# Routed-expert block loop: separate block tables with batched register loads, expert padding shared between two DMA queues, and a reordered VectorE block step

A Trainium2 kernel in raw Bass, reviewed for correctness before it was run.

## The reference

~~~python
import numpy as np
import jax
import jax.numpy as jnp
def _softmax(x, axis=-1):
    return jax.nn.softmax(x, axis=axis)
def _gelu(x):
    return jax.nn.gelu(x, approximate=True)
def _silu(x):
    return jax.nn.silu(x)
def _sigmoid(x):
    return jax.nn.sigmoid(x)
def _layernorm(x, axis=-1, eps=1e-05):
    m = jnp.mean(x, axis=axis, keepdims=True)
    v = jnp.var(x, axis=axis, keepdims=True)
    return (x - m) / jnp.sqrt(v + eps)
def _scatter_add(tgt, idx, src, axis=0):
    return tgt.at[idx].add(src)
def _segment_sum(src, seg, n):
    return jax.ops.segment_sum(src, seg, n)
kernel_name = 'mk_flamingo_gated_d1_seqx_r8_82ab09'
def setup_inputs(seed: int=0):
    np.random.seed(seed)
    _w = jnp.asarray
    def _rec_inputs():
        import jax
        import jax.numpy as jnp
        _rk = jax.random.key(seed)
        x = 7.22e-05 + 1 * jax.random.normal(jax.random.fold_in(_rk, 1), (8, 128, 256), jnp.float32)
        _lenS = 128 - jax.random.randint(jax.random.fold_in(_rk, 7), (8,), 0, max(1, 128 // 4) + 1, jnp.int32)
        _lenS2 = 128 - jax.random.randint(jax.random.fold_in(_rk, 8), (8,), 0, max(1, 128 // 4) + 1, jnp.int32)
        _ctx_2048P = jax.random.normal(jax.random.fold_in(_rk, 11), (8, 16, 256), jnp.float32)
        _ctx_2048c = jax.random.dirichlet(jax.random.fold_in(_rk, 511), 0.3 * jnp.ones((16,), jnp.float32), (8, 128))
        _ctx_2048t = jnp.einsum('bsk,bkd->bsd', _ctx_2048c, _ctx_2048P)
        _ctx_2048t = _ctx_2048t * jax.lax.rsqrt(jnp.mean(jnp.square(_ctx_2048t)) + 1e-12) * 0.953939
        ctx_2048 = 4.13588e-05 + 0.999923 * (_ctx_2048t + 0.3 * jax.random.normal(jax.random.fold_in(_rk, 611), (8, 128, 256), jnp.float32))
        _g = jax.random.normal(jax.random.fold_in(_rk, 9001), (2, 1), jnp.float32)
        _g = jnp.sign(_g) * jnp.maximum(jnp.abs(_g), 1.0) + (_g == 0) * 1.0
        g_xattn = _g[0]
        g_ffn = _g[1]
        return (x, ctx_2048, g_xattn, g_ffn)
    x, ctx_2048, g_xattn, g_ffn = _rec_inputs()
    def _L0_xattn_setup():
        import jax, jax.numpy as jnp
        import numpy as np
        N_HEADS = 16
        K_CH = 128 // N_HEADS
        SCALE = 1.0 / np.sqrt(K_CH)
        key = jax.random.key(seed)
        ks = jax.random.split(key, 10)
        B, C, T = (4, 128, 256)
        Cout = 128
        xavier = lambda k, o, i: jax.random.uniform(k, (o, i), jnp.float32, -1.0, 1.0) * np.sqrt(6.0 / (o + i))
        return {'x': jax.random.normal(ks[0], (B, C, T), jnp.float32), 'c': jax.random.normal(ks[1], (B, C, T), jnp.float32), 'Wq': xavier(ks[2], C, C), 'bq': jnp.zeros((C,), jnp.float32), 'Wk': xavier(ks[3], C, C), 'bk': jnp.zeros((C,), jnp.float32), 'Wv': xavier(ks[4], C, C), 'bv': jnp.zeros((C,), jnp.float32), 'Wo': xavier(ks[5], Cout, C), 'bo': jnp.zeros((Cout,), jnp.float32)}
    _L0_xattn_all = _L0_xattn_setup()
    _L0_xattn_in = {k: v for k, v in _L0_xattn_all.items() if k in ('Wq', 'bq', 'Wk', 'bk', 'Wv', 'bv', 'Wo', 'bo')}
    del _L0_xattn_all
    def _L0_ffn_setup():
        import jax, jax.numpy as jnp
        import numpy as np
        H = 256
        M = 176
        E = 32
        TOPK = 6
        G = 8
        TOPK_G = 4
        SH = 2
        B, S = (1, 128)
        key = jax.random.key(seed)
        ks = jax.random.split(key, 9)
        sc = 0.02
        return {'x': jax.random.normal(ks[0], (B, S, H), dtype=jnp.float32), 'w_router': jax.random.normal(ks[1], (H, E), dtype=jnp.float32) * sc, 'corr_bias': jax.random.normal(ks[2], (E,), dtype=jnp.float32) * 0.1, 'gate_w': jax.random.normal(ks[3], (E, H, M), dtype=jnp.float32) * sc, 'up_w': jax.random.normal(ks[4], (E, H, M), dtype=jnp.float32) * sc, 'down_w': jax.random.normal(ks[5], (E, M, H), dtype=jnp.float32) * sc, 'sh_gate_w': jax.random.normal(ks[6], (H, M * SH), dtype=jnp.float32) * sc, 'sh_up_w': jax.random.normal(ks[7], (H, M * SH), dtype=jnp.float32) * sc, 'sh_down_w': jax.random.normal(ks[8], (M * SH, H), dtype=jnp.float32) * sc}
    _L0_ffn_all = _L0_ffn_setup()
    _L0_ffn_in = {k: v for k, v in _L0_ffn_all.items() if k in ('w_router', 'corr_bias', 'gate_w', 'up_w', 'down_w', 'sh_gate_w', 'sh_up_w', 'sh_down_w')}
    del _L0_ffn_all
    return {'x': x, 'ctx_2048': ctx_2048, 'g_xattn': g_xattn, 'g_ffn': g_ffn, 'L0_xattn_Wq': _L0_xattn_in['Wq'], 'L0_xattn_bq': _L0_xattn_in['bq'], 'L0_xattn_Wk': _L0_xattn_in['Wk'], 'L0_xattn_bk': _L0_xattn_in['bk'], 'L0_xattn_Wv': _L0_xattn_in['Wv'], 'L0_xattn_bv': _L0_xattn_in['bv'], 'L0_xattn_Wo': _L0_xattn_in['Wo'], 'L0_xattn_bo': _L0_xattn_in['bo'], 'L0_ffn_w_router': _L0_ffn_in['w_router'], 'L0_ffn_corr_bias': _L0_ffn_in['corr_bias'], 'L0_ffn_gate_w': _L0_ffn_in['gate_w'], 'L0_ffn_up_w': _L0_ffn_in['up_w'], 'L0_ffn_down_w': _L0_ffn_in['down_w'], 'L0_ffn_sh_gate_w': _L0_ffn_in['sh_gate_w'], 'L0_ffn_sh_up_w': _L0_ffn_in['sh_up_w'], 'L0_ffn_sh_down_w': _L0_ffn_in['sh_down_w']}
def reference(x, ctx_2048, g_xattn, g_ffn, L0_xattn_Wq, L0_xattn_bq, L0_xattn_Wk, L0_xattn_bk, L0_xattn_Wv, L0_xattn_bv, L0_xattn_Wo, L0_xattn_bo, L0_ffn_w_router, L0_ffn_corr_bias, L0_ffn_gate_w, L0_ffn_up_w, L0_ffn_down_w, L0_ffn_sh_gate_w, L0_ffn_sh_up_w, L0_ffn_sh_down_w):
    import jax
    import jax.numpy as jnp
    def _L0_xattn_ref(x, c, Wq, bq, Wk, bk, Wv, bv, Wo, bo):
        import jax, jax.numpy as jnp
        import numpy as np
        N_HEADS = 16
        K_CH = 128 // N_HEADS
        SCALE = 1.0 / np.sqrt(K_CH)
        B, C, T = x.shape
        H, K = (N_HEADS, K_CH)
        q = jnp.einsum('oc,bct->bot', Wq, x) + bq[None, :, None]
        k = jnp.einsum('oc,bct->bot', Wk, c) + bk[None, :, None]
        v = jnp.einsum('oc,bct->bot', Wv, c) + bv[None, :, None]
        q = q.reshape(B, H, K, T)
        k = k.reshape(B, H, K, -1)
        v = v.reshape(B, H, K, -1)
        scores = jnp.einsum('bhkt,bhks->bhts', q, k) * SCALE
        p = jax.nn.softmax(scores, axis=-1)
        out = jnp.einsum('bhts,bhks->bhkt', p, v)
        out = out.reshape(B, H * K, T)
        return jnp.einsum('oc,bct->bot', Wo, out) + bo[None, :, None]
    def _L0_ffn_ref(x, w_router, corr_bias, gate_w, up_w, down_w, sh_gate_w, sh_up_w, sh_down_w):
        import jax, jax.numpy as jnp
        import numpy as np
        H = 256
        M = 176
        E = 32
        TOPK = 6
        G = 8
        TOPK_G = 4
        SH = 2
        B, S = (1, 128)
        b, s, h = x.shape
        xf = x.reshape(-1, h)
        T = xf.shape[0]
        logits = xf @ w_router
        scores = jax.nn.sigmoid(logits)
        sfc = scores + corr_bias
        grp = sfc.reshape(T, G, E // G)
        top2, _ = jax.lax.top_k(grp, 2)
        group_scores = top2.sum(-1)
        _, gidx = jax.lax.top_k(group_scores, TOPK_G)
        group_mask = jax.nn.one_hot(gidx, G, dtype=jnp.float32).sum(axis=1) > 0
        score_mask = jnp.repeat(group_mask, E // G, axis=1)
        masked = jnp.where(score_mask, sfc, -jnp.inf)
        _, topk_idx = jax.lax.top_k(masked, TOPK)
        topk_w = jnp.take_along_axis(scores, topk_idx, axis=1)
        combine = jnp.zeros((T, E), dtype=x.dtype).at[jnp.arange(T)[:, None], topk_idx].add(topk_w)
        g = jnp.einsum('th,ehm->etm', xf, gate_w)
        u = jnp.einsum('th,ehm->etm', xf, up_w)
        eo = jnp.einsum('etm,emh->eth', jax.nn.silu(g) * u, down_w)
        routed = jnp.einsum('te,eth->th', combine, eo)
        shared = jax.nn.silu(xf @ sh_gate_w) * (xf @ sh_up_w) @ sh_down_w
        return (routed + shared).reshape(b, s, h)
    x = x + jnp.tanh(g_xattn[0]) * _L0_xattn_ref(_layernorm(x, axis=-1), ctx_2048, L0_xattn_Wq, L0_xattn_bq, L0_xattn_Wk, L0_xattn_bk, L0_xattn_Wv, L0_xattn_bv, L0_xattn_Wo, L0_xattn_bo)
    x = x + jnp.tanh(g_ffn[0]) * _L0_ffn_ref(_layernorm(x, axis=-1), L0_ffn_w_router, L0_ffn_corr_bias, L0_ffn_gate_w, L0_ffn_up_w, L0_ffn_down_w, L0_ffn_sh_gate_w, L0_ffn_sh_up_w, L0_ffn_sh_down_w)
    return x
_drawn_inputs = setup_inputs
def setup_inputs(seed=0):
    import zlib
    import numpy as np
    out = dict(_drawn_inputs(seed))
    spreads = {'L0_xattn_bq': (0.0, 0.378),
     'L0_xattn_bk': (0.0, 0.8),
     'L0_xattn_bv': (0.0, 0.1),
     'L0_xattn_bo': (0.0, 0.1)}
    factors = {'L0_ffn_w_router': 4.539,
     'L0_ffn_corr_bias': 3.857,
     'L0_ffn_gate_w': 3.242,
     'L0_ffn_up_w': 3.207,
     'L0_ffn_down_w': 3.216,
     'L0_ffn_sh_gate_w': 3.19,
     'L0_ffn_sh_up_w': 3.124,
     'L0_ffn_sh_down_w': 3.137}
    for name, (base, spread) in spreads.items():
        noise = np.random.default_rng([zlib.crc32(name.encode()), seed]).standard_normal(out[name].shape)
        drawn = base * np.exp(spread * noise) if base else spread * noise
        out[name] = jnp.asarray(drawn.astype(out[name].dtype))
    for name, factor in factors.items():
        out[name] = (out[name] * factor).astype(out[name].dtype)
    return out
~~~

## The kernel before

This version passed the check below.

Parts that the change does not touch are left out, as marked.

~~~python
from contextlib import ExitStack
import concourse.bass as bass
from concourse import mybir
F32 = mybir.dt.float32
F16 = mybir.dt.float16
I32 = mybir.dt.int32
U32 = mybir.dt.uint32
ALU = mybir.AluOpType
ACT = mybir.ActivationFunctionType
AXX = mybir.AxisListType.X
B, C, T = 8, 128, 256
NH, KC = 16, 8
NG, NJ = 4, 4
NE, M = 32, 176
MH = M // 2
KT = T // 128
GROUPS, TOPG, TOPK = 8, 4, 6
SCALE = float(KC) ** -0.5
EPS = 1e-5
WS = 64.0
ROW = 3 * KC
ROUTE_STEPS = 29
DISPATCH_STEPS = 4
N = B * C
CAP = N + 128
SPARE = NE * CAP
NB = (N * TOPK + NE * 127) // 128
PAY = T + 1 + NE
WB = 4
WR = 8
WW = KT * 2 * 2 * M
WD = 2 * 2 * T
WX = WW + WD
LOADS_AT, ROW_AT, PLACE_AT, EXPERT_AT, COLS = 0, 1, 2, 4, 5
TABLE_STEPS = 12
PACK_AT = ["A1", "A3", "A5", "A7"]
RANK_AT, COUNT_AT, TABLE_AT = 0, 2, 5
RING = 3
NP = 4
TURNS = ["A0", "A1", "B0", "WO", "A2", "RK", "B1", "PROJ", "A3", "B2", "A4", "B3", "XT", "A5", "B4",
         "QS", "KS", "A6", "A7", "B5", "LG", "NMT", "B6", "B7"]
DVE_TURNS = ["next x", "A0", "A1", "residual", "A2", "places", "weights0", "A3", "norm", "A4", "split", "A5", "row",
             "weights1", "A6", "A7", "maxima", "weights2", "route", "weights3", "out"]
USES = [len(TURNS[s::RING]) for s in range(RING)]
def slot(job):
    return TURNS.index(job) % RING
def use(job, n):
    return USES[slot(job)] * n + TURNS.index(job) // RING
def build(nc, x, ctx_in, g_xattn, g_ffn, Wq, bq, Wk, bk, Wv, bv, Wo, bo, w_router, corr_bias,
          gate_w, up_w, down_w, sh_gate_w, sh_up_w, sh_down_w, out):
    with ExitStack() as stack:
        def sb(name, shape, dt=F32):
            return stack.enter_context(nc.sbuf_tensor(name, shape, dt))
        def sem(name):
            return stack.enter_context(nc.semaphore(name))
# ... lines 56 to 95 left out
        Pb = wide[:, 2 * half_wide:].rearrange("p (n g t) -> p n g t", n=NP, g=NG)
        ring_w = wide[:, 0:WR * WX // 2].bitcast(F16)
        rD = sb("rD", [128, T])
        on = sb("on", [128, T])
# ... lines 100 to 122 left out
        emsum = sb("emsum", [128, NE], F16)
        counting = sb("counting", [128, 2 * (NE + 1) + (B + 1) + 8 * NE], I32)
        counts = sb("counts", [128, 2 * (NE + 1) + (B + 1) + 8 * NE])
        first_row = counts[:, 0:NE]
        pad_row = counts[:, NE + 1:2 * NE + 2]
        number = counts[:, 2 * NE + 2:2 * NE + 3 + B]
        full = counts[:, 2 * NE + 3 + B:].rearrange("p (e k) -> p e k", k=8)
        dp = sb("dp", [128, 3, NE])
        place = sb("place", [128, 2, TOPK], U32)
        pad_place = sb("pad_place", [128, NE], U32)
        filling = sb("filling", [128, PAY])
        tb = sb("tb", [128, 4, NE])
        over = sb("over", [128, NE, 8])
        cols = sb("cols", [128, 9])
        delta = sb("delta", [128, 2, NE])
        table = sb("table", [1, 128, COLS], I32)
        blocks_to = sb("blocks_to", [1, NE], I32)
        wraw = sb("wraw", [128, 2, KT, 2, M])
        draw = sb("draw", [MH, 2, 2, T])
        pk = sb("pk", [128, 2, WX], F16)
        W = pk[:, :, 0:WW].rearrange("p b (k a m) -> p b k a m", k=KT, a=2)
        D = pk[0:MH, :, WW:WX].rearrange("p b (c a n) -> p b c a n", c=2, a=2)
        sg = sb("sg", [128, 2, M])
        h = sb("h", [128, 2, M])
        hT = sb("hT", [MH, 2, 2, 2, 128], F16)
        acc = sb("acc", [128, B, T])
        acc1 = vM[:, :, :, :, :].rearrange("p a b c d -> p (a b c d)").rearrange("p (b t) -> p b t", b=B)
        bx = sb("bx", [128, WB, PAY])
        bid = sb("bid", [128, WB], U32)
        ident16 = sb("ident16", [128, 128], F16)
        bxT = sb("bxT", [128, 2, 2, KT, 128], F16)
        bsg = sb("bsg", [128, 2, M])
        bh = sb("bh", [128, 2, M])
        bhT = sb("bhT", [MH, 2, 2, 2, 128], F16)
        by = sb("by", [128, WB, T])
        tick = sb("tick", [128, 2])
        XS = nc.dram_tensor("rows_by_expert", (SPARE + 128, PAY), F32).ap()
        PACK = nc.dram_tensor("split_weights", (NE, 128, WX), F16).ap()
        SUM = [nc.dram_tensor(f"routed_sum{i}", (N + 128, T), F32).ap() for i in range(2)]
        ps = stack.enter_context(nc.psum_tensor("ps", [128, 8, 512], F32))
        def ring(job):
            s = slot(job)
            return ps[:, 2 * s:2 * s + 2, :].rearrange("p a b -> p (a b)")
        def od(par):
            return ps[:, 6 + par, :]
        filled = [sem(f"ring_filled{s}") for s in range(RING)]
        emptied = [sem(f"ring_emptied{s}") for s in range(RING)]
# ... lines 170 to 209 left out
        hT_filled = sem("hT_filled")
        hT_hi = sem("hT_hi")
        hT_lo = sem("hT_lo")
        y_done = sem("y_done")
        acc_done = sem("acc_done")
        fin_done = sem("fin_done")
        dp_step = sem("dp_step")
        sent = [sem("sent0"), sem("sent1")]
        pads_sent = sem("pads_sent")
        zeroed = sem("zeroed")
        rank7_filled = sem("rank7_filled")
        counts_filled = sem("counts_filled")
        tb_step = sem("tb_step")
        table_filled = sem("table_filled")
        table_ready = sem("table_ready")
        bx_in = [sem(f"bx_in{j}") for j in range(WB)]
        stored = sem("stored")
        experts_in = sem("experts_in")
        bhT_hi = sem("bhT_hi")
        bid_done = sem("bid_done")
        bxT_filled = sem("bxT_filled")
        bxT_done = sem("bxT_done")
        bgu_done = sem("bgu_done")
        bsilu_done = sem("bsilu_done")
        bh_done = sem("bh_done")
        bhT_filled = sem("bhT_filled")
        bhT_done = sem("bhT_done")
        by_filled = sem("by_filled")
        by_done = sem("by_done")
# ... lines 239 to 247 left out
        block = stack.enter_context(nc.Block())
        def wait_filled(eng, job, n):
            eng.wait_ge(filled[slot(job)], use(job, n) + 1)
        def wait_emptied(eng, job, n):
            eng.wait_ge(emptied[slot(job)], use(job, n) + 1)
        def link(eng, semaphore, base, count):
            done = [0]
            def step(instruction):
                done[0] += 1
                assert done[0] <= count
                instruction.then_inc(semaphore, 1)
                eng.wait_ge(semaphore, base + done[0])
            return step
        def periods(eng, period):
            period(0, 0)
            period(1, 1)
            period(2, 2)
            with eng.Fori(0, 2) as t:
                period(3, t * 2 + 3)
                period(4, t * 2 + 4)
            period(7, 7)
            period(8, 8)
            period(9, 9)
        def blocks(eng, step):
            first = 2 * WB - 1
            rounds = (NB - (WB - 1) - first) // WB
            for b in range(first):
                step(b, b % WB)
            with eng.Fori(0, rounds) as t:
                for u in range(WB):
                    step(t * WB + (first + u), (first + u) % WB)
            for b in range(first + WB * rounds, NB + 2):
                step(b, b % WB)
        def since(b, k):
            return not isinstance(b, int) or b >= k
        def until(b):
            return not isinstance(b, int) or b < NB
        def has(kind, job):
            if job[0] == "A" or job == "NMT":
                return kind < B
            if job[0] == "B":
                return 1 <= kind <= B
            if job in ("PROJ", "QS", "KS"):
                return kind < B - 1
            return kind >= (3 if job == "RK" else 2)
        @block.sync
        def _(sp):
# ... lines 295 to 313 left out
            def period(kind, n):
                if kind >= B:
                    return
                for i in range(4):
                    r = n * 4 + i
# ... lines 319 to 330 left out
            def fetch_expert(e, u):
                sp.dma_start(ring_w[:, WX * u:WX * u + WX], PACK[e]).then_inc(experts_in, 16)
            for e in range(WR):
                if e >= 1:
                    sp.wait_ge(experts_in, 16 * e)
                fetch_expert(e, e)
            sp.wait_ge(table_ready, 1)
            with sp.Fori(0, NE // WR - 1) as t:
                for u in range(WR):
                    last_block = sp.value_load(blocks_to[0:1, bass.ds(t * WR + u, 1)], min_val=1, max_val=NB + 1)
                    sp.wait_ge(experts_in, t * (16 * WR) + 16 * (u + WR))
                    sp.wait_ge(by_filled, last_block)
                    fetch_expert(t * WR + (WR + u), u)
            for i in range(2):
                sp.wait_ge(added[i], 16 * ((NB + 1 - i) // 2))
                sp.dma_start((acc, acc1)[i][:, :, :], SUM[i][0:N].rearrange("(b p) t -> p b t", p=128)).then_inc(sums_in, 16)
            for b in range(B):
# ... lines 348 to 351 left out
        def _(pool):
# ... lines 353 to 384 left out
            pool.wait_ge(setup_done, 2)
            nc.gpsimd.dma_start(XS[SPARE:SPARE + 128], filling[:, :]).then_inc(sent[0], 16)
            nc.gpsimd.dma_start(SUM[0][N:N + 128, 0:T], filling[:, 0:T]).then_inc(sent[1], 16)
            pool.wait_ge(qkv0_ready, 3)
            split_low(0)
# ... lines 390 to 429 left out
            def send(c, par):
                pool.wait_ge(dp_step, DISPATCH_STEPS * (c + 1) + 1)
                pool.wait_ge(send_tick, c + 1)
                nc.gpsimd.tensor_tensor(tick[:, 0:1], zeros[:, 0:1], zeros[:, 0:1], ALU.add).then_inc(send_tick, 1)
                for k in range(TOPK):
                    nc.gpsimd.indirect_dma_start(XS, bass.IndirectOffsetOnAxis(ap=place[:, par, k:k + 1], axis=0),
                                                 pay[:, par, :], None).then_inc(sent[par], 16)
            periods(pool, period)
            send(B - 1, (B - 1) % 2)
            pool.wait_ge(tb_step, 1)
            for e in range(NE):
                nc.gpsimd.indirect_dma_start(XS, bass.IndirectOffsetOnAxis(ap=pad_place[:, e:e + 1], axis=0),
                                             filling[:, :], None).then_inc(pads_sent, 16)
            def add_block(b, j):
                if not until(b):
                    return
                buf = j % 2
                pool.wait_ge(by_done, b + 1)
                pool.wait_ge(bid_done, b + 1)
                if since(b, 2):
                    pool.wait_ge(added[buf], (b - buf) * 8)
                pool.wait_ge(add_tick, b)
                nc.gpsimd.tensor_tensor(tick[:, 1:2], zeros[:, 0:1], zeros[:, 0:1], ALU.add).then_inc(add_tick, 1)
                nc.gpsimd.indirect_dma_start(SUM[buf], bass.IndirectOffsetOnAxis(ap=bid[:, j:j + 1], axis=0),
                                             by[:, j, :], None, compute_op=ALU.add).then_inc(added[buf], 16)
            pool.wait_ge(zeroed, 16 * 3)
            pool.wait_ge(sent[1], 16)
            blocks(pool, add_block)
        @block.scalar
        def _(act):
# ... lines 460 to 481 left out
            def mask_k(par):
                for g in range(NG):
                    rows = slice(32 * g, 32 * g + 32)
                    act.activation(kM[rows, par, :, g, :], kS[rows, par, :, :], ACT.Copy).then_inc(k_masked, 1)
            def exps(u, b, n, kind):
                wait_filled(act, f"B{u}", n)
                if not (kind == 1 and u < NP):
                    act.wait_ge(p_used, 8 * b + u - NP + 1)
                act.activation(Pb[:, u % NP, :, :], ring(f"B{u}").rearrange("p (g t) -> p g t", g=NG), ACT.Exp,
# ... lines 491 to 504 left out
            def period(kind, n):
                par = kind % 2
                c = n - 2
                for job in TURNS:
                    if job in PACK_AT[:4 if kind < B else 2 if kind == B else 0]:
                        i = PACK_AT.index(job)
                        scale_weights(n * 4 + i, i % 2)
                    if not has(kind, job):
                        continue
                    if job[0] == "B":
# ... lines 515 to 553 left out
            def high(i, buf, fresh=False):
                act.wait_ge(hT_filled, i + 1)
                if not fresh:
                    act.wait_ge(y_done, i - 1)
                act.activation(hT[:, buf, 0, :, :], ps[0:MH, 2 + buf, 0:256].rearrange("p (c t) -> p c t", c=2),
                               ACT.Copy).then_inc(hT_hi, 1)
            for i in range(2 * B):
                buf = i % 2
                act.wait_ge(gu_done, i + 1)
                if i >= 2:
                    act.wait_ge(h_done, i - 1)
                act.activation(sg[:, buf, :], ps[:, buf, 0:M], ACT.Silu, scale=1.0 / WS).then_inc(silu_done, 1)
                if i >= 1:
                    high(i - 1, 1 - buf, i < 3)
            high(2 * B - 1, 1)
            def fetch(b, j):
                if not until(b):
                    return
                r = nc.values_load(table[0:1, bass.ds(b, 1), ROW_AT:ROW_AT + 1].rearrange("p a b -> p (a b)"),
                                   engines=[mybir.EngineType.Activation], min_val=0, max_val=SPARE,
                                   skip_runtime_bounds_check_because="the table's making takes the minimum with SPARE")
                if since(b, WB):
                    act.wait_ge(bh_done, b - WB + 1)
                act.dma_start(bx[:, j, :], XS[bass.ds(r, 128)]).then_inc(bx_in[j], 16)
            def keep_xT(b, buf):
                if not until(b):
                    return
                loads = act.value_load(table[0:1, bass.ds(b, 1), LOADS_AT:LOADS_AT + 1].rearrange("p a b -> p (a b)"),
                                       min_val=16, max_val=16 * NE)
                act.wait_ge(experts_in, loads)
                act.wait_ge(bxT_filled, b + 1)
                if since(b, 2):
                    act.wait_ge(bgu_done, b - 1)
                act.activation(bxT[:, buf, :, :, :],
                               ps[:, 6 + buf, :].bitcast(F16)[:, 0:512].rearrange("p (a k t) -> p a k t", a=2, k=KT),
                               ACT.Copy).then_inc(bxT_done, 1)
            def step(b, j):
                buf = j % 2
                keep_xT(b + 1, 1 - buf)
                if until(b):
                    act.wait_ge(bgu_done, b + 1)
                    if since(b, 2):
                        act.wait_ge(bh_done, b - 1)
                    act.activation(bsg[:, buf, :], ps[:, buf, 0:M], ACT.Silu, scale=1.0 / WS).then_inc(bsilu_done, 1)
                fetch(b + WB - 1, (j + WB - 1) % WB)
                if since(b, 1) and until(b - 1):
                    act.wait_ge(bhT_filled, b)
                    if since(b, 3):
                        act.wait_ge(by_filled, b - 1)
                    act.activation(bhT[:, 1 - buf, 0, :, :], ps[0:MH, 3 - buf, 0:256].rearrange("p (c t) -> p c t", c=2),
                                   ACT.Copy).then_inc(bhT_hi, 1)
            for par in range(2):
                act.wait_ge(sent[par], 16 * TOPK * B // 2 + 16)
            act.wait_ge(pads_sent, 16 * NE)
            act.wait_ge(table_ready, 1)
            for b in range(WB - 1):
                fetch(b, b)
            keep_xT(0, 0)
            blocks(act, step)
        @block.tensor
        def _(pe):
            def take(job, n, first=False):
                before = use(job, n)
                if not (isinstance(before, int) and before == 0):
                    pe.wait_ge(emptied[slot(job)], before)
            pe.wait_ge(consts_in, 16 * 12)
            pe.wait_ge(pool_setup, 1)
            for i in range(4):
# ... lines 622 to 669 left out
            def weigh(u, n, kind, par):
# ... lines 671 to 677 left out
                for g in range(NG):
                    rows = slice(32 * g, 32 * g + 32)
                    pe.matmul(od(par)[rows, 0:T], vM[:, par, sc, J, rows], Pb[:, u % NP, g, :],
                              start=(u == 0), stop=(u == 7), skip_group_check=True, tile_position=(0, 32 * g))
                    last = pe.matmul(od(par)[rows, T:2 * T], onesM[:, J, rows], Pb[:, u % NP, g, :],
# ... lines 683 to 739 left out
            def gate_up(i, k, par, fresh):
                buf = k % 2
                if not fresh:
                    pe.wait_ge(h_done, i - 1)
                n = 0
                for kt in range(KT):
                    for a, w in ((0, 0), (0, 1), (1, 0)):
                        last = pe.matmul(ps[:, buf, 0:2 * M], xT[:, k, kt, a, :], W[:, par, kt, w, :],
                                         start=(n == 0), stop=(n == 5))
                        n += 1
                last.then_inc(gu_done, 1)
            def turn(i, buf, fresh):
                pe.wait_ge(h_done, i + 1)
                if not fresh:
                    pe.wait_ge(hT_lo, i - 1)
                for c in range(2):
                    last = pe.transpose(ps[0:MH, 2 + buf, 128 * c:128 * c + 128], h[:, buf, MH * c:MH * c + MH],
                                        ident[:, :])
                last.then_inc(hT_filled, 1)
            def down(i, buf, par, fresh):
                pe.wait_ge(hT_lo, i + 1)
                if not fresh:
                    pe.wait_ge(acc_done, i - 1 + B)
                n = 0
                for c in range(2):
                    for a, w in ((0, 0), (0, 1), (1, 0)):
                        last = pe.matmul(ps[:, 4 + buf, 0:T], hT[:, buf, a, c, :], D[:, par, c, w, :],
                                         start=(n == 0), stop=(n == 5))
                        n += 1
# ... lines 769 to 772 left out
            for i in range(2 * B + 2):
# ... lines 774 to 787 left out
                if i == TABLE_AT:
                    pe.wait_ge(tb_step, TABLE_STEPS)
                    for k in range(3):
                        last = pe.matmul(od(0)[0:1, 128 * k:128 * k + 128], cols[:, 6 + k:7 + k],
                                         ident[:, :], start=True, stop=True)
                    last.then_inc(table_filled, 1)
            def turn_x(b, j):
                if not until(b):
                    return
                buf = j % 2
                pe.wait_ge(bx_in[j], (b - j) * 4 + 16)
                for k in range(2 * KT):
                    part = slice(128 * k, 128 * k + 128)
                    last = pe.transpose(ps[:, 6 + buf, :].bitcast(F16)[:, part], bx[:, j, 0:T].bitcast(F16)[:, part],
                                        ident16[:, :])
                last.then_inc(bxT_filled, 1)
            def step(b, j):
                buf = j % 2
                turn_x(b + 1, (j + 1) % WB)
                place_2, place_0 = nc.values_load_multi_w_load_instructions(
                    table[0:1, bass.ds(b, 1), PLACE_AT:PLACE_AT + 2].rearrange("p a b -> p (a b)"),
                    engines=[mybir.EngineType.PE], min_val=0, max_val=(WR - 1) * WX,
                    skip_runtime_bounds_check_because="a place is WX times the expert's number modulo WR")[1]
                if until(b):
                    pe.wait_ge(bxT_done, b + 1)
                    n = 0
                    for k in range(KT):
                        for a, w in ((0, 0), (0, 1), (1, 0)):
                            last = pe.matmul(ps[:, buf, 0:2 * M], bxT[:, buf, a, k, :],
                                             ring_w[:, bass.ds(place_0 + (2 * k + w) * 2 * M, 2 * M)],
                                             start=(n == 0), stop=(n == 5))
                            n += 1
                    last.then_inc(bgu_done, 1)
                if since(b, 1) and until(b - 1):
                    pe.wait_ge(bh_done, b)
                    for c in range(2):
                        last = pe.transpose(ps[0:MH, 3 - buf, 128 * c:128 * c + 128],
                                            bh[:, 1 - buf, MH * c:MH * c + MH], ident[:, :])
                    last.then_inc(bhT_filled, 1)
                if since(b, 2) and until(b - 2):
                    pe.wait_ge(bhT_done, b - 1)
                    n = 0
                    for c in range(2):
                        for a, w in ((0, 0), (0, 1), (1, 0)):
                            last = pe.matmul(ps[:, 4 + buf, 0:T], bhT[:, buf, a, c, :],
                                             ring_w[0:MH, bass.ds(place_2 + (WW + (2 * c + w) * T), T)],
                                             start=(n == 0), stop=(n == 5))
                            n += 1
                    last.then_inc(by_filled, 1)
            pe.wait_ge(acc_done, 3 * B)
            pe.wait_ge(table_ready, 1)
            pe.sem_inc(by_filled, 1)
            turn_x(0, 0)
            blocks(pe, step)
        @block.vector
        def _(dve):
            dve.memset(zeros[:, :], 0.0).then_inc(memsets, 1)
            for tile in (nmx[:, :, :, :, :], pick[:, :, :, :, :, :], onesM[:, :, :], kM[:, :, :, :, :],
                         q2M[:, :, :, :, :], vM[:, :, :, :, :]):
                dve.memset(tile, 0.0).then_inc(memsets, 1)
            dve.memset(filling[:, :], 0.0).then_inc(memsets, 1)
            dve.memset(ones[:, :], 1.0).then_inc(memsets, 1)
            dve.memset(ones16[:, :], 1.0).then_inc(memsets, 1)
            dve.memset(pk[64:128, :, WW:WX], 0.0).then_inc(memsets, 1)
            dve.memset(delta[:, :, :], 0.0).then_inc(memsets, 1)
            dve.memset(table[:, 0:2, PLACE_AT], 0).then_inc(memsets, 1)
            dve.wait_ge(memsets, 13)
            dve.memset(delta[:, 0, 0:NE - 1], float(WX)).then_inc(memsets, 1)
            by_slot = delta[:, 0, :].rearrange("p (a b) -> p a b", b=WR)
            dve.wait_ge(memsets, 14)
            dve.memset(by_slot[:, 0:NE // WR - 1, WR - 1], -float(WX * (WR - 1))).then_inc(memsets, 1)
            dve.memset(delta[:, 1, 0:NE - 1], 1.0).then_inc(memsets, 1)
            dve.memset(emsum[:, :], 0.0).then_inc(dp_step, 1)
            for k in range(B):
                dve.memset(acc[:, k, :], 0.0).then_inc(acc_done, 1)
# ... lines 863 to 869 left out
            dve.wait_ge(setup_done, 1)
            dve.tensor_copy(filling[:, T:T + 1], number[:, B:B + 1])
            by_group = ident[:, :].rearrange("p (g j c) -> p j g c", g=NG, j=NJ)
            for which, rows in enumerate(((0, 1), (2,), (0, 2), (1,))):
                for r in rows:
                    for J in range(NJ):
                        dve.tensor_copy(pick[:, which, J, :, r, :], by_group[:, J, :, :])
# ... lines 877 to 883 left out
            dve.wait_ge(ln1, 2 * B)
            dve.tensor_scalar(ve[:, :], mv[:, :, 1], EPS, None, ALU.add).then_inc(ln1, 1)
            dve.wait_ge(ln1_act, 2)
            step = link(dve, ln1, 2 * B + 1, 4)
# ... lines 888 to 906 left out
            def stack_maxima(n, par, kind):
# ... lines 908 to 913 left out
                for g in range(NG):
                    rows = slice(32 * g, 32 * g + 32)
                    dve.tensor_copy(q2M[rows, par, :, g, :], q2S[rows, :, :]).then_inc(q2_masked, 1)
            def keep_keys(n, par, kind):
                if kind > 0:
# ... lines 919 to 959 left out
            def route(n, par):
# ... lines 961 to 963 left out
                NQ = NE // GROUPS
# ... lines 965 to 979 left out
                step(dve.tensor_tensor(row(9, 8), row(5, 8), row(8, 8), ALU.add))
                def best(values, width, count, r):
                    dve.tensor_copy(row(r + 1, 8), values[:, 0:8])
                    step(dve.max(row(r, 8), values))
# ... lines 984 to 1018 left out
            def period(kind, n):
                par = kind % 2
                for job in DVE_TURNS:
# ... lines 1022 to 1037 left out
                    elif job == "places" and has(kind, "RK"):
# ... lines 1039 to 1042 left out
                        dispatch(n - 3, 1 - par)
                    elif job[0:7] == "weights":
                        i = int(job[7])
                        if kind < B or kind == B and i < 2:
# ... lines 1047 to 1057 left out
            def low(i, buf):
                dve.wait_ge(hT_hi, i + 1)
                dve.tensor_tensor(hT[:, buf, 1, :, :], ps[0:MH, 2 + buf, 0:256].rearrange("p (c t) -> p c t", c=2),
                                  hT[:, buf, 0, :, :], ALU.subtract).then_inc(hT_lo, 1)
            def add(i):
                k = i % B
                dve.wait_ge(y_done, i + 1)
                dve.wait_ge(acc_done, i + 1)
                dve.scalar_tensor_tensor(out=acc[:, k, :], in0=ps[:, 4 + i % 2, 0:T], scalar=1.0 / WS, in1=acc[:, k, :],
                                         op0=ALU.mult, op1=ALU.add).then_inc(acc_done, 1)
            def make_table():
                dve.wait_ge(counts_filled, 1)
                n_e = od(1)[:, 0:NE]
                step = link(dve, tb_step, 0, TABLE_STEPS)
                step(dve.tensor_tensor(pad_place[:, 0:NE], n_e, pad_row[:, 0:NE], ALU.add))
                step(dve.tensor_tensor(over[:, :, :], n_e.unsqueeze(2).to_broadcast([128, NE, 8]), full, ALU.is_gt))
                step(dve.tensor_reduce(tb[:, 0, :], over[:, :, :], AXX, ALU.add))
                step(dve.tensor_tensor_scan(tb[:, 1, :], ones[:, 0:NE], tb[:, 0, :], zeros[:, 0:1], ALU.mult, ALU.add))
                b = number[:, 0:1]
                step(dve.scalar_tensor_tensor(out=tb[:, 2, :], in0=tb[:, 1, :], scalar=b, in1=ones[:, 0:NE],
                                              op0=ALU.is_le, op1=ALU.mult, accum_out=cols[:, 0:1]))
                step(dve.scalar_tensor_tensor(out=tb[:, 3, :], in0=tb[:, 1, :], scalar=b, in1=tb[:, 0, :],
                                              op0=ALU.is_le, op1=ALU.mult, accum_out=cols[:, 1:2]))
                step(dve.tensor_tensor(cols[:, 2:3], b, cols[:, 1:2], ALU.subtract))
                step(dve.tensor_scalar(cols[:, 3:4], cols[:, 2:3], 128.0, None, ALU.mult))
                step(dve.scalar_tensor_tensor(out=cols[:, 4:5], in0=cols[:, 0:1], scalar=float(CAP), in1=cols[:, 3:4],
                                              op0=ALU.mult, op1=ALU.add))
                step(dve.tensor_scalar(cols[:, 6:7], cols[:, 4:5], float(SPARE), None, ALU.min))
                for k in range(2):
                    step(dve.scalar_tensor_tensor(out=tb[:, 2, :], in0=tb[:, 1, :], scalar=b, in1=delta[:, k, :],
                                                  op0=ALU.is_le, op1=ALU.mult, accum_out=cols[:, 7 + k:8 + k]))
                dve.tensor_scalar(blocks_to[:, :], tb[0:1, 1, :], 1.0, None, ALU.add)
            dve.wait_ge(zeroed, 16 * 3)
            for i in range(2 * B + 3):
                if i < 2 * B:
                    dve.wait_ge(silu_done, i + 1)
                    if i >= 2:
                        dve.wait_ge(hT_filled, i - 1)
                    dve.scalar_tensor_tensor(out=h[:, i % 2, :], in0=ps[:, i % 2, M:2 * M], scalar=1.0 / WS,
                                             in1=sg[:, i % 2, :], op0=ALU.mult, op1=ALU.mult).then_inc(h_done, 1)
                if 1 <= i <= 2 * B:
# ... lines 1099 to 1102 left out
                    dve.wait_ge(rank7_filled, 1)
                    dve.tensor_tensor(dp[:, 0, :], od(0)[:, 0:NE], first_row, ALU.add).then_inc(rank7_read, 1)
                    dve.wait_ge(rank7_read, 1)
                    dispatch(B - 1, (B - 1) % 2)
                if i == COUNT_AT:
                    make_table()
                if i == TABLE_AT:
                    dve.wait_ge(table_filled, 1)
                    row, weights, expert = (od(0)[0:1, 128 * k:128 * k + 128] for k in range(3))
                    dve.tensor_scalar(table[:, :, LOADS_AT], expert, 1.0, 16.0, ALU.add, ALU.mult)
                    dve.tensor_copy(table[:, :, ROW_AT], row)
                    dve.tensor_copy(table[:, 2:128, PLACE_AT], weights[:, 0:126])
                    dve.tensor_copy(table[:, :, PLACE_AT + 1], weights)
                    dve.tensor_copy(table[:, :, EXPERT_AT], expert).then_inc(table_ready, 1)
            for b in range(B):
                dve.wait_ge(acc_done, 2 * B + b + 1)
                dve.scalar_tensor_tensor(out=xs[:, b, :], in0=acc[:, b, :], scalar=tg[:, 1:2], in1=xs[:, b, :],
                                         op0=ALU.mult, op1=ALU.add).then_inc(fin_done, 1)
            def step(b, j):
                buf = j % 2
                if until(b):
                    dve.wait_ge(bx_in[j], (b - j) * 4 + 16)
                    if since(b, WB):
                        dve.wait_ge(added[buf], (b - buf) * 8 - 16)
                    dve.tensor_copy(bid[:, j:j + 1], bx[:, j, T:T + 1]).then_inc(bid_done, 1)
                    e = nc.values_load(table[0:1, bass.ds(b, 1), EXPERT_AT:EXPERT_AT + 1].rearrange("p a b -> p (a b)"),
                                       engines=[mybir.EngineType.DVE], min_val=0, max_val=NE - 1,
                                       skip_runtime_bounds_check_because="an expert's number, counted from 0 to 31")
                    dve.wait_ge(bsilu_done, b + 1)
                    dve.wait_ge(bid_done, b + 1)
                    if since(b, 2):
                        dve.wait_ge(bhT_filled, b - 1)
                    dve.scalar_tensor_tensor(out=bh[:, buf, :], in0=ps[:, buf, M:2 * M],
                                             scalar=bx[:, j, bass.ds(e + (T + 1), 1)], in1=bsg[:, buf, :],
                                             op0=ALU.mult, op1=ALU.mult).then_inc(bh_done, 1)
                if since(b, 1) and until(b - 1):
                    dve.wait_ge(bhT_filled, b)
                    dve.wait_ge(bhT_hi, b)
                    dve.tensor_tensor(bhT[:, 1 - buf, 1, :, :], ps[0:MH, 3 - buf, 0:256].rearrange("p (c t) -> p c t", c=2),
                                      bhT[:, 1 - buf, 0, :, :], ALU.subtract).then_inc(bhT_done, 1)
                if since(b, 2) and until(b - 2):
                    dve.wait_ge(by_filled, b)
                    if since(b, 6):
                        dve.wait_ge(added[buf], (b - buf) * 8 - 32)
                    dve.tensor_scalar(by[:, (j - 2) % WB, :], ps[:, 4 + buf, 0:T], 1.0 / WS, None, ALU.mult)\
                       .then_inc(by_done, 1)
            dve.wait_ge(fin_done, B)
            blocks(dve, step)
            dve.wait_ge(sums_in, 32)
            for b in range(B):
                dve.tensor_tensor(acc1[:, b, :], acc[:, b, :], acc1[:, b, :], ALU.add).then_inc(tail_sum, 1)
            for b in range(B):
                dve.wait_ge(tail_sum, b + 1)
                dve.scalar_tensor_tensor(out=xs[:, b, :], in0=acc1[:, b, :], scalar=tg[:, 1:2], in1=xs[:, b, :],
                                         op0=ALU.mult, op1=ALU.add).then_inc(out_ready, 1)
    return nc
_INS = ["x", "ctx_2048", "g_xattn", "g_ffn", "L0_xattn_Wq", "L0_xattn_bq", "L0_xattn_Wk", "L0_xattn_bk",
        "L0_xattn_Wv", "L0_xattn_bv", "L0_xattn_Wo", "L0_xattn_bo", "L0_ffn_w_router", "L0_ffn_corr_bias",
        "L0_ffn_gate_w", "L0_ffn_up_w", "L0_ffn_down_w", "L0_ffn_sh_gate_w", "L0_ffn_sh_up_w", "L0_ffn_sh_down_w"]
_OUT = (8, 128, 256)
def kernel(**inputs):
    import numpy as np
    import concourse.bacc as bacc
    from concourse.bass_utils import run_bass_kernel_spmd
    nc = bacc.Bacc("TRN2", target_bir_lowering=False, num_devices=1)
    arrays, args = {}, []
    for name in _INS:
        a = np.ascontiguousarray(inputs[name])
        arrays[f"in_{name}"] = a
        args.append(nc.dram_tensor(f"in_{name}", a.shape, mybir.dt.from_np(a.dtype), kind="ExternalInput").ap())
    args.append(nc.dram_tensor("out", _OUT, F32, kind="ExternalOutput").ap())
    build(nc, *args)
    return run_bass_kernel_spmd(nc, [arrays], core_ids=[0]).results[0]["out"]
~~~

## The change

The change shortens the routed-expert phase. The five-column `table` becomes four flat tables, and the entries of all but `loads_of` are loaded for a whole group of block steps in one call through `begin`, not once per step. Twelve of the 32 padding writes move from Pool's indirect DMAs to plain ScalarE-issued DMAs inside the shared-expert loop. VectorE now makes the low half of `bhT` before the next `bh`, so TensorE's wait on `bh_done` also covers `bhT` and its own `bhT_done` wait is kept only for the last block.

~~~diff
--- before.py
+++ after.py
@@ -30,12 +30,13 @@
 WR = 8
 WW = KT * 2 * 2 * M
 WD = 2 * 2 * T
 WX = WW + WD
-LOADS_AT, ROW_AT, PLACE_AT, EXPERT_AT, COLS = 0, 1, 2, 4, 5
 TABLE_STEPS = 12
 PACK_AT = ["A1", "A3", "A5", "A7"]
 RANK_AT, COUNT_AT, TABLE_AT = 0, 2, 5
+PADS_AT = 4
+POOL_PADS = NE - (2 * B - PADS_AT)
 RING = 3
 NP = 4
 TURNS = ["A0", "A1", "B0", "WO", "A2", "RK", "B1", "PROJ", "A3", "B2", "A4", "B3", "XT", "A5", "B4",
          "QS", "KS", "A6", "A7", "B5", "LG", "NMT", "B6", "B7"]
@@ -134,9 +135,12 @@
         tb = sb("tb", [128, 4, NE])
         over = sb("over", [128, NE, 8])
         cols = sb("cols", [128, 9])
         delta = sb("delta", [128, 2, NE])
-        table = sb("table", [1, 128, COLS], I32)
+        row_of = sb("row_of", [1, 128], I32)
+        expert_of = sb("expert_of", [1, 128], I32)
+        loads_of = sb("loads_of", [1, 128], I32)
+        place_of = sb("place_of", [1, 2 + 128], I32)
         blocks_to = sb("blocks_to", [1, NE], I32)
         wraw = sb("wraw", [128, 2, KT, 2, M])
         draw = sb("draw", [MH, 2, 2, T])
         pk = sb("pk", [128, 2, WX], F16)
@@ -215,8 +219,9 @@
         fin_done = sem("fin_done")
         dp_step = sem("dp_step")
         sent = [sem("sent0"), sem("sent1")]
         pads_sent = sem("pads_sent")
+        more_pads_sent = sem("more_pads_sent")
         zeroed = sem("zeroed")
         rank7_filled = sem("rank7_filled")
         counts_filled = sem("counts_filled")
         tb_step = sem("tb_step")
@@ -267,18 +272,23 @@
                 period(4, t * 2 + 4)
             period(7, 7)
             period(8, 8)
             period(9, 9)
-        def blocks(eng, step):
+        def blocks(eng, step, begin=lambda b, count: None):
+            def steps(start, b, count):
+                given = begin(b, count)
+                for u in range(count):
+                    step(b + u, (start + u) % WB, u, given)
             first = 2 * WB - 1
             rounds = (NB - (WB - 1) - first) // WB
-            for b in range(first):
-                step(b, b % WB)
+            steps(0, 0, first)
             with eng.Fori(0, rounds) as t:
-                for u in range(WB):
-                    step(t * WB + (first + u), (first + u) % WB)
-            for b in range(first + WB * rounds, NB + 2):
-                step(b, b % WB)
+                steps(first, t * WB + first, WB)
+            steps(first, first + WB * rounds, NB + 2 - first - WB * rounds)
+        def entries(engine, row, b, count, top):
+            return nc.values_load_multi_w_load_instructions(
+                row[0:1, bass.ds(b, count)], engines=[engine], min_val=0, max_val=top,
+                skip_runtime_bounds_check_because="the tables' entries are bounded by how they are made")[1]
         def since(b, k):
             return not isinstance(b, int) or b >= k
         def until(b):
             return not isinstance(b, int) or b < NB
@@ -436,12 +446,12 @@
                                                  pay[:, par, :], None).then_inc(sent[par], 16)
             periods(pool, period)
             send(B - 1, (B - 1) % 2)
             pool.wait_ge(tb_step, 1)
-            for e in range(NE):
+            for e in range(POOL_PADS):
                 nc.gpsimd.indirect_dma_start(XS, bass.IndirectOffsetOnAxis(ap=pad_place[:, e:e + 1], axis=0),
                                              filling[:, :], None).then_inc(pads_sent, 16)
-            def add_block(b, j):
+            def add_block(b, j, u, given):
                 if not until(b):
                     return
                 buf = j % 2
                 pool.wait_ge(by_done, b + 1)
@@ -564,53 +574,58 @@
                     act.wait_ge(h_done, i - 1)
                 act.activation(sg[:, buf, :], ps[:, buf, 0:M], ACT.Silu, scale=1.0 / WS).then_inc(silu_done, 1)
                 if i >= 1:
                     high(i - 1, 1 - buf, i < 3)
+                if i == PADS_AT:
+                    act.wait_ge(tb_step, 1)
+                if i >= PADS_AT:
+                    e = POOL_PADS + i - PADS_AT
+                    row, = entries(mybir.EngineType.Activation, pad_place, e, 1, SPARE)
+                    act.dma_start(XS[bass.ds(row, 128)], filling[:, :]).then_inc(more_pads_sent, 16)
             high(2 * B - 1, 1)
-            def fetch(b, j):
-                if not until(b):
-                    return
-                r = nc.values_load(table[0:1, bass.ds(b, 1), ROW_AT:ROW_AT + 1].rearrange("p a b -> p (a b)"),
-                                   engines=[mybir.EngineType.Activation], min_val=0, max_val=SPARE,
-                                   skip_runtime_bounds_check_because="the table's making takes the minimum with SPARE")
+            def fetch(b, j, row):
                 if since(b, WB):
                     act.wait_ge(bh_done, b - WB + 1)
-                act.dma_start(bx[:, j, :], XS[bass.ds(r, 128)]).then_inc(bx_in[j], 16)
+                act.dma_start(bx[:, j, :], XS[bass.ds(row, 128)]).then_inc(bx_in[j], 16)
             def keep_xT(b, buf):
                 if not until(b):
                     return
-                loads = act.value_load(table[0:1, bass.ds(b, 1), LOADS_AT:LOADS_AT + 1].rearrange("p a b -> p (a b)"),
-                                       min_val=16, max_val=16 * NE)
+                loads = act.value_load(loads_of[0:1, bass.ds(b, 1)], min_val=16, max_val=16 * NE)
                 act.wait_ge(experts_in, loads)
                 act.wait_ge(bxT_filled, b + 1)
                 if since(b, 2):
                     act.wait_ge(bgu_done, b - 1)
                 act.activation(bxT[:, buf, :, :, :],
                                ps[:, 6 + buf, :].bitcast(F16)[:, 0:512].rearrange("p (a k t) -> p a k t", a=2, k=KT),
                                ACT.Copy).then_inc(bxT_done, 1)
-            def step(b, j):
+            def begin(b, count):
+                return entries(mybir.EngineType.Activation, row_of, b + WB - 1, count, SPARE)
+            def step(b, j, u, rows):
                 buf = j % 2
                 keep_xT(b + 1, 1 - buf)
                 if until(b):
                     act.wait_ge(bgu_done, b + 1)
                     if since(b, 2):
                         act.wait_ge(bh_done, b - 1)
                     act.activation(bsg[:, buf, :], ps[:, buf, 0:M], ACT.Silu, scale=1.0 / WS).then_inc(bsilu_done, 1)
-                fetch(b + WB - 1, (j + WB - 1) % WB)
+                if until(b + WB - 1):
+                    fetch(b + WB - 1, (j + WB - 1) % WB, rows[u])
                 if since(b, 1) and until(b - 1):
                     act.wait_ge(bhT_filled, b)
                     if since(b, 3):
                         act.wait_ge(by_filled, b - 1)
                     act.activation(bhT[:, 1 - buf, 0, :, :], ps[0:MH, 3 - buf, 0:256].rearrange("p (c t) -> p c t", c=2),
                                    ACT.Copy).then_inc(bhT_hi, 1)
             for par in range(2):
                 act.wait_ge(sent[par], 16 * TOPK * B // 2 + 16)
-            act.wait_ge(pads_sent, 16 * NE)
+            act.wait_ge(pads_sent, 16 * POOL_PADS)
+            act.wait_ge(more_pads_sent, 16 * (NE - POOL_PADS))
             act.wait_ge(table_ready, 1)
+            first_rows = entries(mybir.EngineType.Activation, row_of, 0, WB - 1, SPARE)
             for b in range(WB - 1):
-                fetch(b, b)
+                fetch(b, b, first_rows[b])
             keep_xT(0, 0)
-            blocks(act, step)
+            blocks(act, step, begin)
         @block.tensor
         def _(pe):
             def take(job, n, first=False):
                 before = use(job, n)
@@ -800,15 +815,14 @@
                     part = slice(128 * k, 128 * k + 128)
                     last = pe.transpose(ps[:, 6 + buf, :].bitcast(F16)[:, part], bx[:, j, 0:T].bitcast(F16)[:, part],
                                         ident16[:, :])
                 last.then_inc(bxT_filled, 1)
-            def step(b, j):
+            def begin(b, count):
+                return entries(mybir.EngineType.PE, place_of, b, count + 2, (WR - 1) * WX)
+            def step(b, j, u, places):
                 buf = j % 2
+                place_2, place_0 = places[u], places[u + 2]
                 turn_x(b + 1, (j + 1) % WB)
-                place_2, place_0 = nc.values_load_multi_w_load_instructions(
-                    table[0:1, bass.ds(b, 1), PLACE_AT:PLACE_AT + 2].rearrange("p a b -> p (a b)"),
-                    engines=[mybir.EngineType.PE], min_val=0, max_val=(WR - 1) * WX,
-                    skip_runtime_bounds_check_because="a place is WX times the expert's number modulo WR")[1]
                 if until(b):
                     pe.wait_ge(bxT_done, b + 1)
                     n = 0
                     for k in range(KT):
@@ -824,9 +838,10 @@
                         last = pe.transpose(ps[0:MH, 3 - buf, 128 * c:128 * c + 128],
                                             bh[:, 1 - buf, MH * c:MH * c + MH], ident[:, :])
                     last.then_inc(bhT_filled, 1)
                 if since(b, 2) and until(b - 2):
-                    pe.wait_ge(bhT_done, b - 1)
+                    if not until(b - 1):
+                        pe.wait_ge(bhT_done, b - 1)
                     n = 0
                     for c in range(2):
                         for a, w in ((0, 0), (0, 1), (1, 0)):
                             last = pe.matmul(ps[:, 4 + buf, 0:T], bhT[:, buf, a, c, :],
@@ -837,9 +852,9 @@
             pe.wait_ge(acc_done, 3 * B)
             pe.wait_ge(table_ready, 1)
             pe.sem_inc(by_filled, 1)
             turn_x(0, 0)
-            blocks(pe, step)
+            blocks(pe, step, begin)
         @block.vector
         def _(dve):
             dve.memset(zeros[:, :], 0.0).then_inc(memsets, 1)
             for tile in (nmx[:, :, :, :, :], pick[:, :, :, :, :, :], onesM[:, :, :], kM[:, :, :, :, :],
@@ -849,9 +864,9 @@
             dve.memset(ones[:, :], 1.0).then_inc(memsets, 1)
             dve.memset(ones16[:, :], 1.0).then_inc(memsets, 1)
             dve.memset(pk[64:128, :, WW:WX], 0.0).then_inc(memsets, 1)
             dve.memset(delta[:, :, :], 0.0).then_inc(memsets, 1)
-            dve.memset(table[:, 0:2, PLACE_AT], 0).then_inc(memsets, 1)
+            dve.memset(place_of[:, 0:2], 0).then_inc(memsets, 1)
             dve.wait_ge(memsets, 13)
             dve.memset(delta[:, 0, 0:NE - 1], float(WX)).then_inc(memsets, 1)
             by_slot = delta[:, 0, :].rearrange("p (a b) -> p a b", b=WR)
             dve.wait_ge(memsets, 14)
@@ -1108,47 +1123,44 @@
                     make_table()
                 if i == TABLE_AT:
                     dve.wait_ge(table_filled, 1)
                     row, weights, expert = (od(0)[0:1, 128 * k:128 * k + 128] for k in range(3))
-                    dve.tensor_scalar(table[:, :, LOADS_AT], expert, 1.0, 16.0, ALU.add, ALU.mult)
-                    dve.tensor_copy(table[:, :, ROW_AT], row)
-                    dve.tensor_copy(table[:, 2:128, PLACE_AT], weights[:, 0:126])
-                    dve.tensor_copy(table[:, :, PLACE_AT + 1], weights)
-                    dve.tensor_copy(table[:, :, EXPERT_AT], expert).then_inc(table_ready, 1)
+                    dve.tensor_scalar(loads_of[:, :], expert, 1.0, 16.0, ALU.add, ALU.mult)
+                    dve.tensor_copy(row_of[:, :], row)
+                    dve.tensor_copy(place_of[:, 2:130], weights)
+                    dve.tensor_copy(expert_of[:, :], expert).then_inc(table_ready, 1)
             for b in range(B):
                 dve.wait_ge(acc_done, 2 * B + b + 1)
                 dve.scalar_tensor_tensor(out=xs[:, b, :], in0=acc[:, b, :], scalar=tg[:, 1:2], in1=xs[:, b, :],
                                          op0=ALU.mult, op1=ALU.add).then_inc(fin_done, 1)
-            def step(b, j):
+            def begin(b, count):
+                return entries(mybir.EngineType.DVE, expert_of, b, count, NE - 1)
+            def step(b, j, u, experts):
                 buf = j % 2
                 if until(b):
                     dve.wait_ge(bx_in[j], (b - j) * 4 + 16)
                     if since(b, WB):
                         dve.wait_ge(added[buf], (b - buf) * 8 - 16)
                     dve.tensor_copy(bid[:, j:j + 1], bx[:, j, T:T + 1]).then_inc(bid_done, 1)
-                    e = nc.values_load(table[0:1, bass.ds(b, 1), EXPERT_AT:EXPERT_AT + 1].rearrange("p a b -> p (a b)"),
-                                       engines=[mybir.EngineType.DVE], min_val=0, max_val=NE - 1,
-                                       skip_runtime_bounds_check_because="an expert's number, counted from 0 to 31")
-                    dve.wait_ge(bsilu_done, b + 1)
-                    dve.wait_ge(bid_done, b + 1)
-                    if since(b, 2):
-                        dve.wait_ge(bhT_filled, b - 1)
-                    dve.scalar_tensor_tensor(out=bh[:, buf, :], in0=ps[:, buf, M:2 * M],
-                                             scalar=bx[:, j, bass.ds(e + (T + 1), 1)], in1=bsg[:, buf, :],
-                                             op0=ALU.mult, op1=ALU.mult).then_inc(bh_done, 1)
                 if since(b, 1) and until(b - 1):
                     dve.wait_ge(bhT_filled, b)
                     dve.wait_ge(bhT_hi, b)
                     dve.tensor_tensor(bhT[:, 1 - buf, 1, :, :], ps[0:MH, 3 - buf, 0:256].rearrange("p (c t) -> p c t", c=2),
                                       bhT[:, 1 - buf, 0, :, :], ALU.subtract).then_inc(bhT_done, 1)
+                if until(b):
+                    dve.wait_ge(bsilu_done, b + 1)
+                    dve.wait_ge(bid_done, b + 1)
+                    dve.scalar_tensor_tensor(out=bh[:, buf, :], in0=ps[:, buf, M:2 * M],
+                                             scalar=bx[:, j, bass.ds(experts[u] + (T + 1), 1)], in1=bsg[:, buf, :],
+                                             op0=ALU.mult, op1=ALU.mult).then_inc(bh_done, 1)
                 if since(b, 2) and until(b - 2):
                     dve.wait_ge(by_filled, b)
                     if since(b, 6):
                         dve.wait_ge(added[buf], (b - buf) * 8 - 32)
                     dve.tensor_scalar(by[:, (j - 2) % WB, :], ps[:, 4 + buf, 0:T], 1.0 / WS, None, ALU.mult)\
                        .then_inc(by_done, 1)
             dve.wait_ge(fin_done, B)
-            blocks(dve, step)
+            blocks(dve, step, begin)
             dve.wait_ge(sums_in, 32)
             for b in range(B):
                 dve.tensor_tensor(acc1[:, b, :], acc[:, b, :], acc1[:, b, :], ALU.add).then_inc(tail_sum, 1)
             for b in range(B):
~~~

## The check

The check is the build for the chip, then a run in the instruction-level simulator with its race detector on. The run must end, and the outputs must be finite and agree with the reference within bounds. The ways it can end:

A. it passes
B. a data race: two accesses to the same memory (SBUF, PSUM or DRAM) that nothing orders, a PSUM bank conflict among them
C. a semaphore race: a wait that different increments can meet, or an increment or clear that is not ordered with a wait and can change what the wait sees
D. deadlock or hang: instructions wait on each other for ever, whether the build finds the cycle, the simulator stops, or the run times out
E. NaN or inf turns up in an output or on the way
F. wrong values: finite, but they differ from the reference by more than the check allows
G. a read of memory that was never written or still holds another tile's data, or an access out of bounds
H. the build refuses the kernel: no space, an operand or instruction that the hardware rules do not allow, or a check of the builder such as low-precision accumulation
I. the chip stops the program with an error

## The review, before the run

Constants: N=1024, CAP=1152, SPARE=36864, NB=79. `blocks` runs b=0..6, then 17 trips of four (7..74), then 75..80.

**Step numbering.** The tail calls `steps(first, 75, 6)`. Its slot is (7+u)%4, which equals (75+u)%4. Safe.

**Table indices.**
- `place_of[:, 2:130]` holds block k's place at k+2. `places[u]` is therefore block b-2 and `places[u + 2]` is block b, as before. The tail reads 75..82 of 130 entries.
- The first two places are zeroed, and the count for `dve.wait_ge(memsets, 13)` is unchanged.
- ScalarE's `begin` reads from b+3, and the tail reads row entries 78..83 of 128, all written. Only `rows[0]` (block 78) is used there. The `until(b + WB - 1)` guard skips the others; in the loop the largest b+3 is 77.

**Table ordering.** PE and ScalarE wait for `table_ready`, raised by the last of four in-order VectorE copies, as before. VectorE now loads `expert_of` before any `bx_in` wait. `dve.wait_ge(fin_done, B)` stands just ahead, and those increments come from VectorE instructions issued after the copies. Closed.

**Dropped `bhT_done` wait.** At PE step b, down(b-2) needs low(b-2).
- That now runs in VectorE step b-1 ahead of bh(b-1), so `pe.wait_ge(bh_done, b)` implies it.
- The high half follows transitively, because VectorE waited for `bhT_hi` first.
- At b=79, `bh_done` 79 covers low(77). At b=80 no `bh_done` wait exists, and `if not until(b - 1)` keeps `bhT_done` 79.
- Transposes into bank `3 - buf` need low(b-3), which `bh_done` b-1 covers.
- Bank `4 + buf` was last read by by(b-4) in VectorE step b-2, before bh(b-1).

**Dropped `bhT_filled, b - 1` wait before `bh`.** The stronger `bhT_filled, b` now precedes it for every b≥1.

**Cycles in the new order.**
- VectorE step b waits for hi(b-1) in ScalarE step b. That sits behind silu(b), needing gate/up(b), and fetch(b+3), needing `bh_done` b from VectorE step b-1.
- PE's transpose(b-1) also needs only `bh_done` b. gate/up(b) needs keep_xT(b) from ScalarE step b-1.
- No edge points forward. With ScalarE stopped in step b on `experts_in`, PE still reaches down(b-2), as before.

**PSUM banks.** VectorE's reads still follow ScalarE's through `bhT_hi` and `bsilu_done`. Gate/up(b+2) into bank `buf` follows the `bh_done` b+1 wait of step b+1. Safe.

**Padding split.**
- POOL_PADS = 32-(16-4) = 20. ScalarE sends e=20..31 at i=4..15. The waits are 16·20 and 16·12, so counts match.
- ScalarE waits for `tb_step` 1, the increment of the `pad_place` write. It comes from VectorE turn 2, which needs ScalarE only through turn 2, so the wait at turn 4 closes no cycle.
- Partition 0 of `pad_place` gives the first row, assuming `pad_row` (filled in omitted lines) is e·CAP+p. 128 consecutive rows then match the indirect form. The largest start is 31·1152+1024 = 36736, in range.
- `filling` was finished earlier on VectorE.

**Least trusted place.** The ScalarE writes to `XS` are not ordered against Pool's last sends and its pads. Real rows are disjoint: sends use ranks below n_e, pads use n_e..n_e+127, and CAP leaves room. Only a detector that charges an indirect DMA with all of `XS` would object. The earlier code already left the `XS[SPARE:...]` write and the six sends unwaited among themselves. The Trainium skill's page "DMA: Bandwidth & Descriptors" says a shared queue does not order DMAs, which favours exact footprints.

**Builder.** The multi-value load grows from two values to nine on PE, and `pad_place` is U32 where the tables were I32. Register pressure or a load limit is possible, but nothing shown suggests one. The new tables use less SBUF than `table` did.

**Numerics.** Values and accumulation order within each product are unchanged.

Chances: A 78%, B 8%, C 2%, D 3%, E 0.5%, F 2%, G 1%, H 5%, I 0.5%.

Forecast: A.

## The result

The version passed the check.

## Why

The version passed; no variant with a part left out was run. What follows is read from the code, and each named slip is not run.

**The dropped `bhT_done` wait.** In step b, TensorE's `down` reads `bhT` of block b-2. VectorE writes that low half in its step b-1, before `bh` of block b-1. `pe.wait_ge(bh_done, b)` waits for that `bh`, so it also covers the low half. The high half follows because VectorE waited on `bhT_hi` first.

With NB = 79, `bh_done` ends at 79 and the wait is last executed in step 79. Step 80 has only the `down` of block 78, so `if not until(b - 1):` restores `pe.wait_ge(bhT_done, b - 1)` with value 79. Leaving VectorE in its old order, with `bh` first, would have let `bh_done` b arrive before the low half of block b-2. Omitting the step-80 wait would have left the last block's `down` without a wait for its `bhT`.

**No new cycle.** VectorE's step b now needs `bhT_filled` b before its own `bh`. TensorE makes that transpose after gate/up of block b, which needs `keep_xT(b)` from ScalarE's step b-1. The transpose itself needs only `bh_done` b, from VectorE's step b-1. The high half comes from ScalarE's step b, after the silu of block b and after `fetch(b + 3)`, which needs `bh_done` b. None of these needs VectorE's step b. Had the low half for block b been placed ahead of `bh` of block b itself, the transpose it reads could not exist yet, and the engines would have stopped.

**Reuse of `bh` and its banks.** The old wait `bhT_filled, b - 1` guarded the overwrite of `bh[:, buf, :]`. The stronger `dve.wait_ge(bhT_filled, b)` now precedes `bh` in every step from 1 to 78. Gate/up of block b+2 into the same bank still follows the `bh_done` b+1 wait in TensorE's step b+1.

**Table indices.** `place_of` is shifted by two, so `places[u]` is block b-2 and `places[u + 2]` is block b. TensorE's last group covers entries 75 to 82 of 130. ScalarE's last group starts at 78 and covers 78 to 83 of 128. Only `rows[0]` of it is used, because `if until(b + WB - 1):` stops the rest. Loading `count` entries instead of `count + 2` on TensorE would have left `places[u + 2]` outside the list for the last two steps of each group.

**Padding.** `POOL_PADS` is 20. ScalarE sends the other 12 in turns 4 to 15, and the two waits ask for 16·20 and 16·12. The index read is ordered by `act.wait_ge(tb_step, 1)`. If `pad_row` is e·CAP + p and n_e is the same on every partition, each ScalarE write covers the same 128 rows as the indirect form. Pads then reach at most n_e + 127, which is at most 1151 and below CAP. If `dispatch`, whose body is left out, places payload rows at e·CAP plus ranks below n_e, payload and padding rows, and neighbouring experts' rows, are disjoint.

**Not settled.** The lines that fill `pad_row` and `first_row` and the body of `dispatch` are left out, as are some waits around `counts_filled`. One pass does not show how the detector measures an indirect DMA's footprint, only that it raised nothing here. Neither does it speak for routings other than the one that was run, such as one in which many neighbouring experts receive no rows, nor show any gain in speed.

## On a chip

For every block but the last, TensorE now learns that the low half of `bhT` has landed through the completion of the following VectorE instruction. The Trainium skill's page "VectorE: DVE Perf Modes" reports a same-engine read just after a write as stale without a semaphore and clean with one intervening instruction, but it does not measure this cross-engine form. No chip run is shown, so neither that ordering nor any gain in time is confirmed on hardware.

## The review in hindsight

The forecast was right. The deciding step was to place `low(b-2)` before `bh(b-1)` in VectorE's step b-1, and then to count the end: "At b=80 no `bh_done` wait exists, and `if not until(b - 1)` keeps `bhT_done` 79." That closed the one removed wait that could have exposed unfinished data.

Tracing the stronger `bhT_filled, b` wait back through TensorE and ScalarE closed the question of a new cycle with step numbers.

The place of least trust was the ScalarE writes to `XS` beside Pool's indirect DMAs. The disjoint row ranges argue for safety, and the run agreed. The review marked openly that this rests on `pad_row` being e·CAP + p, a line left out above.

One thin spot is that the review took for granted that a later VectorE instruction's completion stands for an earlier one's. It named the `table_ready` pattern for the tables, "the last of four in-order VectorE copies, as before", but did not tie it to `bhT`.

## What to carry to other kernels

When a wait is removed because another wait implies it, find the compute instruction that raises the implying semaphore and check that the covered compute write stands before it on the same engine, or that this engine waited for the write first. That position is something to check; the run here does not show that it suffices on a chip. Then check the prologue and epilogue steps in which the implying wait is not executed.

When per-step table reads become one read per group, recount offset, length and last index for the head, the loop and the tail separately. When writes are split over two queues, give each its own semaphore, make the reader wait for both totals, and show that the rows are disjoint, since neither a shared destination nor a shared queue orders the landing of the writes.
